# Expert phase start-up: constant loads divided between two semaphores, first z load moved to the front, weight splitting moved into the second lead-in period

A Trainium2 kernel in raw Bass, reviewed for correctness before it was run.

## The reference

~~~python
import numpy as np
import jax
import jax.numpy as jnp
def _softmax(x, axis=-1):
    return jax.nn.softmax(x, axis=axis)
def _gelu(x):
    return jax.nn.gelu(x, approximate=True)
def _silu(x):
    return jax.nn.silu(x)
def _sigmoid(x):
    return jax.nn.sigmoid(x)
def _layernorm(x, axis=-1, eps=1e-05):
    m = jnp.mean(x, axis=axis, keepdims=True)
    v = jnp.var(x, axis=axis, keepdims=True)
    return (x - m) / jnp.sqrt(v + eps)
def _scatter_add(tgt, idx, src, axis=0):
    return tgt.at[idx].add(src)
def _segment_sum(src, seg, n):
    return jax.ops.segment_sum(src, seg, n)
kernel_name = 'mk_seq_postln_d1_jaxref_r4_a01e9a'
def setup_inputs(seed: int=0):
    np.random.seed(seed)
    _w = jnp.asarray
    def _L0_attn_setup():
        import jax, jax.numpy as jnp
        import numpy as np
        from jax import lax
        B, S, D = (8, 256, 256)
        DH = D // 2
        H = 8
        DK = DH // H
        DFF = 4 * D
        ALPHA, BETA = (0.1, 0.1)
        EPS = 1e-05
        PARAM_SPECS = [('wq1', (DH, DH)), ('bq1', (DH,)), ('wk1', (DH, DH)), ('bk1', (DH,)), ('wv1', (DH, DH)), ('bv1', (DH,)), ('wo1', (DH, DH)), ('bo1', (DH,)), ('wq2', (DH, DH)), ('bq2', (DH,)), ('wk2', (DH, DH)), ('bk2', (DH,)), ('wv2', (DH, DH)), ('bv2', (DH,)), ('wo2', (DH, DH)), ('bo2', (DH,)), ('g1', (DH,)), ('be1', (DH,)), ('g2', (DH,)), ('be2', (DH,)), ('w_ff1', (DFF, D)), ('b_ff1', (DFF,)), ('w_ff2', (D, DFF)), ('b_ff2', (D,)), ('g_ff', (D,)), ('be_ff', (D,))]
        def layernorm(x, g, b):
            m = jnp.mean(x, axis=-1, keepdims=True)
            v = jnp.mean(jnp.square(x - m), axis=-1, keepdims=True)
            return (x - m) * lax.rsqrt(v + EPS) * g + b
        def mha(xin, wq, bq, wk, bk, wv, bv, wo, bo):
            b, s, _ = xin.shape
            q = (xin @ wq.T + bq).reshape(b, s, H, DK)
            k = (xin @ wk.T + bk).reshape(b, s, H, DK)
            v = (xin @ wv.T + bv).reshape(b, s, H, DK)
            scores = jnp.einsum('bshd,bthd->bhst', q, k) * (1.0 / np.sqrt(DK).astype(np.float32))
            a = jax.nn.softmax(scores, axis=-1)
            o = jnp.einsum('bhst,bthd->bshd', a, v).reshape(b, s, DH)
            return o @ wo.T + bo
        def holt(x, alpha, beta):
            x0 = x[:, 0]
            def step(carry, xt):
                level, trend = carry
                nl = alpha * xt + (1.0 - alpha) * (level + trend)
                nt = beta * (nl - level) + (1.0 - beta) * trend
                return ((nl, nt), nl)
            _, lv = lax.scan(step, (x0, jnp.zeros_like(x0)), jnp.swapaxes(x[:, 1:], 0, 1))
            return jnp.concatenate([x0[:, None], jnp.swapaxes(lv, 0, 1)], axis=1)
        key = jax.random.key(seed)
        inp = {'x': jax.random.normal(jax.random.fold_in(key, 0), (B, S, D), jnp.float32)}
        for i, (name, shape) in enumerate(PARAM_SPECS):
            k = jax.random.fold_in(key, i + 1)
            if name.startswith('g'):
                inp[name] = jnp.ones(shape, jnp.float32)
            elif name.startswith('b'):
                inp[name] = jnp.zeros(shape, jnp.float32)
            else:
                inp[name] = jax.random.normal(k, shape, jnp.float32) * 0.02
        return inp
    _L0_attn_in = _L0_attn_setup()
    def _L0_ffn_setup():
        import jax, jax.numpy as jnp
        import numpy as np
        E = 16
        K = 4
        NG = 4
        TG = 2
        SCALE = 2.5
        NORM_TOPK = True
        H = 256
        I = 128
        SH_I = I * 2
        B, S = (2, 512)
        key = jax.random.key(seed)
        ks = jax.random.split(key, 9)
        def w(k, shape, fan_in):
            return jax.random.normal(k, shape, jnp.float32) * (1.0 / np.sqrt(fan_in))
        return {'hidden_states': jax.random.normal(ks[0], (B, S, H), jnp.float32), 'gate_w': w(ks[1], (E, H), H), 'gate_bias': jnp.zeros((E,), jnp.float32), 'Wg': w(ks[2], (E, I, H), H), 'Wu': w(ks[3], (E, I, H), H), 'Wd': w(ks[4], (E, H, I), I), 'Ws_g': w(ks[5], (SH_I, H), H), 'Ws_u': w(ks[6], (SH_I, H), H), 'Ws_d': w(ks[7], (H, SH_I), SH_I)}
    _L0_ffn_in = _L0_ffn_setup()
    _d = {'L0_attn_x': _L0_attn_in['x'], 'L0_attn_wq1': _L0_attn_in['wq1'], 'L0_attn_bq1': _L0_attn_in['bq1'], 'L0_attn_wk1': _L0_attn_in['wk1'], 'L0_attn_bk1': _L0_attn_in['bk1'], 'L0_attn_wv1': _L0_attn_in['wv1'], 'L0_attn_bv1': _L0_attn_in['bv1'], 'L0_attn_wo1': _L0_attn_in['wo1'], 'L0_attn_bo1': _L0_attn_in['bo1'], 'L0_attn_wq2': _L0_attn_in['wq2'], 'L0_attn_bq2': _L0_attn_in['bq2'], 'L0_attn_wk2': _L0_attn_in['wk2'], 'L0_attn_bk2': _L0_attn_in['bk2'], 'L0_attn_wv2': _L0_attn_in['wv2'], 'L0_attn_bv2': _L0_attn_in['bv2'], 'L0_attn_wo2': _L0_attn_in['wo2'], 'L0_attn_bo2': _L0_attn_in['bo2'], 'L0_attn_g1': _L0_attn_in['g1'], 'L0_attn_be1': _L0_attn_in['be1'], 'L0_attn_g2': _L0_attn_in['g2'], 'L0_attn_be2': _L0_attn_in['be2'], 'L0_attn_w_ff1': _L0_attn_in['w_ff1'], 'L0_attn_b_ff1': _L0_attn_in['b_ff1'], 'L0_attn_w_ff2': _L0_attn_in['w_ff2'], 'L0_attn_b_ff2': _L0_attn_in['b_ff2'], 'L0_attn_g_ff': _L0_attn_in['g_ff'], 'L0_attn_be_ff': _L0_attn_in['be_ff'], 'L0_ffn_gate_w': _L0_ffn_in['gate_w'], 'L0_ffn_gate_bias': _L0_ffn_in['gate_bias'], 'L0_ffn_Wg': _L0_ffn_in['Wg'], 'L0_ffn_Wu': _L0_ffn_in['Wu'], 'L0_ffn_Wd': _L0_ffn_in['Wd'], 'L0_ffn_Ws_g': _L0_ffn_in['Ws_g'], 'L0_ffn_Ws_u': _L0_ffn_in['Ws_u'], 'L0_ffn_Ws_d': _L0_ffn_in['Ws_d']}
    _x0 = _d['L0_attn_x']
    _d['L0_attn_x'] = jax.random.normal(jax.random.fold_in(jax.random.key(seed), 1), (4, 2048, 256), dtype=_x0.dtype)
    del _x0
    return _d
def reference(L0_attn_x, L0_attn_wq1, L0_attn_bq1, L0_attn_wk1, L0_attn_bk1, L0_attn_wv1, L0_attn_bv1, L0_attn_wo1, L0_attn_bo1, L0_attn_wq2, L0_attn_bq2, L0_attn_wk2, L0_attn_bk2, L0_attn_wv2, L0_attn_bv2, L0_attn_wo2, L0_attn_bo2, L0_attn_g1, L0_attn_be1, L0_attn_g2, L0_attn_be2, L0_attn_w_ff1, L0_attn_b_ff1, L0_attn_w_ff2, L0_attn_b_ff2, L0_attn_g_ff, L0_attn_be_ff, L0_ffn_gate_w, L0_ffn_gate_bias, L0_ffn_Wg, L0_ffn_Wu, L0_ffn_Wd, L0_ffn_Ws_g, L0_ffn_Ws_u, L0_ffn_Ws_d):
    def _L0_attn_ref(x, wq1, bq1, wk1, bk1, wv1, bv1, wo1, bo1, wq2, bq2, wk2, bk2, wv2, bv2, wo2, bo2, g1, be1, g2, be2, w_ff1, b_ff1, w_ff2, b_ff2, g_ff, be_ff):
        import jax, jax.numpy as jnp
        import numpy as np
        from jax import lax
        B, S, D = (8, 256, 256)
        DH = D // 2
        H = 8
        DK = DH // H
        DFF = 4 * D
        ALPHA, BETA = (0.1, 0.1)
        EPS = 1e-05
        PARAM_SPECS = [('wq1', (DH, DH)), ('bq1', (DH,)), ('wk1', (DH, DH)), ('bk1', (DH,)), ('wv1', (DH, DH)), ('bv1', (DH,)), ('wo1', (DH, DH)), ('bo1', (DH,)), ('wq2', (DH, DH)), ('bq2', (DH,)), ('wk2', (DH, DH)), ('bk2', (DH,)), ('wv2', (DH, DH)), ('bv2', (DH,)), ('wo2', (DH, DH)), ('bo2', (DH,)), ('g1', (DH,)), ('be1', (DH,)), ('g2', (DH,)), ('be2', (DH,)), ('w_ff1', (DFF, D)), ('b_ff1', (DFF,)), ('w_ff2', (D, DFF)), ('b_ff2', (D,)), ('g_ff', (D,)), ('be_ff', (D,))]
        def layernorm(x, g, b):
            m = jnp.mean(x, axis=-1, keepdims=True)
            v = jnp.mean(jnp.square(x - m), axis=-1, keepdims=True)
            return (x - m) * lax.rsqrt(v + EPS) * g + b
        def mha(xin, wq, bq, wk, bk, wv, bv, wo, bo):
            b, s, _ = xin.shape
            q = (xin @ wq.T + bq).reshape(b, s, H, DK)
            k = (xin @ wk.T + bk).reshape(b, s, H, DK)
            v = (xin @ wv.T + bv).reshape(b, s, H, DK)
            scores = jnp.einsum('bshd,bthd->bhst', q, k) * (1.0 / np.sqrt(DK).astype(np.float32))
            a = jax.nn.softmax(scores, axis=-1)
            o = jnp.einsum('bhst,bthd->bshd', a, v).reshape(b, s, DH)
            return o @ wo.T + bo
        def holt(x, alpha, beta):
            x0 = x[:, 0]
            def step(carry, xt):
                level, trend = carry
                nl = alpha * xt + (1.0 - alpha) * (level + trend)
                nt = beta * (nl - level) + (1.0 - beta) * trend
                return ((nl, nt), nl)
            _, lv = lax.scan(step, (x0, jnp.zeros_like(x0)), jnp.swapaxes(x[:, 1:], 0, 1))
            return jnp.concatenate([x0[:, None], jnp.swapaxes(lv, 0, 1)], axis=1)
        xh = x[:, :, :DH]
        x1 = layernorm(xh + mha(xh, wq1, bq1, wk1, bk1, wv1, bv1, wo1, bo1), g1, be1)
        xs = holt(x, ALPHA, BETA)
        xsh = xs[:, :, :DH]
        x2 = layernorm(xsh + mha(xsh, wq2, bq2, wk2, bk2, wv2, bv2, wo2, bo2), g2, be2)
        y = jnp.concatenate([x1, x2], axis=-1)
        y_ff = jax.nn.relu(y @ w_ff1.T + b_ff1) @ w_ff2.T + b_ff2
        return layernorm(y + y_ff, g_ff, be_ff)
    def _L0_ffn_ref(hidden_states, gate_w, gate_bias, Wg, Wu, Wd, Ws_g, Ws_u, Ws_d):
        import jax, jax.numpy as jnp
        import numpy as np
        E = 16
        K = 4
        NG = 4
        TG = 2
        SCALE = 2.5
        NORM_TOPK = True
        H = 256
        I = 128
        SH_I = I * 2
        B, S = (2, 512)
        x = hidden_states
        b, s, h = x.shape
        n = b * s
        xf = x.reshape(n, h)
        logits = xf @ gate_w.T
        scores = jax.nn.sigmoid(logits)
        sfc = scores + gate_bias
        epg = E // NG
        grp = sfc.reshape(n, NG, epg)
        g_scores = jax.lax.top_k(grp, 2)[0].sum(-1)
        _, gidx = jax.lax.top_k(g_scores, TG)
        gmask = jax.nn.one_hot(gidx, NG, dtype=sfc.dtype).sum(1)
        emask = jnp.repeat(gmask, epg, axis=1)
        masked = jnp.where(emask > 0, sfc, -jnp.inf)
        _, topk_idx = jax.lax.top_k(masked, K)
        topk_w = jnp.take_along_axis(scores, topk_idx, axis=1)
        if K > 1 and NORM_TOPK:
            topk_w = topk_w / (topk_w.sum(-1, keepdims=True) + 1e-20)
        topk_w = topk_w * SCALE
        cw = (jax.nn.one_hot(topk_idx, E, dtype=topk_w.dtype) * topk_w[..., None]).sum(1)
        hg = jnp.einsum('nh,eih->nei', xf, Wg)
        hu = jnp.einsum('nh,eih->nei', xf, Wu)
        act = jax.nn.silu(hg) * hu
        y = jnp.einsum('nei,ne,ehi->nh', act, cw, Wd)
        shared = jax.nn.silu(xf @ Ws_g.T) * (xf @ Ws_u.T) @ Ws_d.T
        y = y + shared
        return (x + y.reshape(b, s, h)).astype(hidden_states.dtype)
    x = L0_attn_x
    x = _layernorm(x + _L0_attn_ref(x, L0_attn_wq1, L0_attn_bq1, L0_attn_wk1, L0_attn_bk1, L0_attn_wv1, L0_attn_bv1, L0_attn_wo1, L0_attn_bo1, L0_attn_wq2, L0_attn_bq2, L0_attn_wk2, L0_attn_bk2, L0_attn_wv2, L0_attn_bv2, L0_attn_wo2, L0_attn_bo2, L0_attn_g1, L0_attn_be1, L0_attn_g2, L0_attn_be2, L0_attn_w_ff1, L0_attn_b_ff1, L0_attn_w_ff2, L0_attn_b_ff2, L0_attn_g_ff, L0_attn_be_ff), axis=-1)
    x = _layernorm(x + _L0_ffn_ref(x, L0_ffn_gate_w, L0_ffn_gate_bias, L0_ffn_Wg, L0_ffn_Wu, L0_ffn_Wd, L0_ffn_Ws_g, L0_ffn_Ws_u, L0_ffn_Ws_d), axis=-1)
    return x
_drawn_inputs = setup_inputs
def setup_inputs(seed=0):
    import zlib
    import numpy as np
    out = dict(_drawn_inputs(seed))
    spreads = {'L0_attn_bq1': (0.0, 0.8),
     'L0_attn_bk1': (0.0, 0.8),
     'L0_attn_bv1': (0.0, 0.1),
     'L0_attn_bo1': (0.0, 0.1),
     'L0_attn_bq2': (0.0, 0.8),
     'L0_attn_bk2': (0.0, 0.8),
     'L0_attn_bv2': (0.0, 0.1),
     'L0_attn_bo2': (0.0, 0.1),
     'L0_attn_g1': (1.0, 0.2),
     'L0_attn_be1': (0.0, 0.1),
     'L0_attn_g2': (1.0, 0.2),
     'L0_attn_be2': (0.0, 0.1),
     'L0_attn_b_ff1': (0.0, 0.1),
     'L0_attn_b_ff2': (0.0, 0.1),
     'L0_attn_g_ff': (1.0, 0.2),
     'L0_attn_be_ff': (0.0, 0.1),
     'L0_ffn_gate_bias': (0.0, 0.1)}
    factors = {'L0_attn_wq1': 8.0,
     'L0_attn_wk1': 8.0,
     'L0_attn_wv1': 8.0,
     'L0_attn_wq2': 8.0,
     'L0_attn_wk2': 8.0,
     'L0_attn_wv2': 4.414}
    for name, (base, spread) in spreads.items():
        noise = np.random.default_rng([zlib.crc32(name.encode()), seed]).standard_normal(out[name].shape)
        drawn = base * np.exp(spread * noise) if base else spread * noise
        out[name] = jnp.asarray(drawn.astype(out[name].dtype))
    for name, factor in factors.items():
        out[name] = (out[name] * factor).astype(out[name].dtype)
    return out
~~~

## The kernel before

This version passed the check below.

Parts that the change does not touch are left out, as marked.

~~~python
import concourse.bass as bass
from concourse import mybir
from contextlib import ExitStack
F32 = mybir.dt.float32
BF16 = mybir.dt.bfloat16
ALU = mybir.AluOpType
ACT = mybir.ActivationFunctionType
AX = mybir.AxisListType
B, S, D = 4, 2048, 256
DH = D // 2
H, DK = 8, 16
T = 128
C = 512
NCH = S // C
NT = S // T
TC = C // T
G = 4
PAIRS = 2 * B
ALPHA, BETA, EPS = 0.1, 0.1, 1e-5
PERIODS = 2 * NCH
STEPS = NT
RING = 3
# ... lines 23 to 52 left out
JOB, JOBS = ring_jobs()
assert JOBS % RING == 0
RUN_IN = ([("qk", w, c) for c in range(NCH) for w in range(2)] + [("v", t, 4) for t in range(0, NT, 4)]
# ... lines 56 to 58 left out
Q_PART = (0, 0, 1, 0, 1, 2)
K_PART = (0, 1, 0, 2, 1, 0)
STACK = 2 * len(Q_PART) * G
COPIES = 4
ROWS = DK * len(Q_PART)
def attention(nc, x_tok, x_feat, holt_in, holt_state, holt_out, holt_carry, x0_rows,
              w_pairs, bias_qk, bias_v, bias_o, identity, xT_pairs, xN_pairs, z_pairs):
    with ExitStack() as ctx:
        sb = lambda name, shape, dt=F32: ctx.enter_context(nc.sbuf_tensor(name, shape, dt))
        sem = lambda name: ctx.enter_context(nc.semaphore(name))
# ... lines 69 to 85 left out
        max_scratch = nc.dram_tensor("max_scratch", [2, G * TC, T], BF16, kind="Internal").ap()
        o_raw = sb("o_raw", [T, C])
        o_tok = sb("o_tok", [T, NT, DH])
        with ExitStack() as early:
            hb = lambda name, shape: early.enter_context(nc.sbuf_tensor(name, shape, F32))
# ... lines 91 to 106 left out
        p_exp = [ctx.enter_context(nc.psum_tensor(f"p_exp{i}", [T, 2, C], F32)) for i in range(2)]
        p_ring = [ctx.enter_context(nc.psum_tensor(f"p_ring{i}", [128, C], F32)) for i in range(RING)]
        p_av = ctx.enter_context(nc.psum_tensor("p_av", [128, C], F32))
# ... lines 110 to 134 left out
        FIN = [p for p in range(PERIODS) if finishes(p)]
# ... lines 136 to 143 left out
        def _(sp):
# ... lines 145 to 162 left out
            def load_res(n, i, pair, c, f):
                sp.wait_ge(res_ready, n * len(FIN) + f + 1)
                sp.dma_start(res[i][:, :, :], xN_pairs[pair, c * C:(c + 1) * C, :].rearrange("(t p) f -> p t f", p=T)
                             ).then_inc(res_loaded, 16)
# ... lines 167 to 172 left out
            sp.sem_inc(res_ready, 2)
            sp.dma_start(ident[:, :], identity).then_inc(once, 16)
            load_qkv(0, x_feat[0, :, :])
            load_o(0)
            for dst, src in [(lout[:, :, :], holt_out), (carry[:, :], holt_carry), (first[:, :], x0_rows),
                             (lin[:, :], holt_in), (lstate[:, :, :], holt_state)] + [
                                 (hx[:, :, b, :], x_tok[b, :, 0:DH].rearrange("(c t) f -> t c f", t=T)) for b in range(B)]:
                sp.dma_start(dst, src).then_inc(holt_loaded, 16)
            sp.wait_ge(ones_set, 4)
            sp.wait_ge(parts_ready, 2 * NCH)
# ... lines 183 to 218 left out
        def _(pe):
# ... lines 220 to 229 left out
            def max_rows(n, job, done):
                bank = ring_bank(n, job)
                pe.wait_ge(max_neg, done)
                nc.tensor.transpose(bank[0:G * TC, 0:T], mneg[:, :], ident[:, :]).then_inc(ring_full, 1)
            def project_qk(n, job, which, c):
                bank = ring_bank(n, job)
# ... lines 236 to 419 left out
        def _(dve):
# ... lines 421 to 525 left out
            take_features(PAIRS, 1)
            add_residual(PAIRS, 2, 0, PAIRS * len(FIN), 2 * PAIRS + 1)
        @block.gpsimd
        def _(pool):
            def split(n, job, which, i, c, done):
                parts = qk_part[which]
                cols = slice(c * C, (c + 1) * C)
                pool.wait_ge(ring_read, ring_of(n, job) + 1)
                pool.sem_inc(pool_passed, 1)
                nc.gpsimd.tensor_copy(parts[0][:, cols], qk_f[i % 2][:, :]).then_inc(split_step, 1)
                pool.wait_ge(split_step, 3 * done + 1)
                nc.gpsimd.tensor_tensor(rest[:, :], qk_f[i % 2][:, :], parts[0][:, cols], ALU.subtract
                                        ).then_inc(split_step, 1)
                pool.wait_ge(split_step, 3 * done + 2)
                pool.sem_inc(pool_passed, 1)
                nc.gpsimd.tensor_copy(parts[1][:, cols], rest[:, :]).then_inc(split_step, 1)
                pool.wait_ge(split_step, 3 * done + 3)
                nc.gpsimd.tensor_tensor(parts[2][:, cols], rest[:, :], parts[1][:, cols], ALU.subtract
                                        ).then_inc(parts_ready, 1)
                pool.wait_ge(parts_ready, done + 1)
            def place_values(g, done):
                pool.sem_inc(pool_passed, 1)
                nc.gpsimd.tensor_copy(va[:, :, g * G:(g + 1) * G, 0:DK],
                                      vs[:, :, g * G * DK:(g + 1) * G * DK].rearrange("p t (h d) -> p t h d", h=G)
                                      ).then_inc(v_copied, 1)
            def bias_residual(i, done, loads, last):
                pool.wait_ge(res_loaded, 16 * (done + 1))
                pool.wait_ge(ring_read, last)
                pool.wait_ge(o_loaded, 32 * loads)
                nc.gpsimd.tensor_tensor(res_b[:, :, :], res[i][:, :, :],
                                        bo[:, :].rearrange("p (o f) -> p o f", o=1).broadcast_to([T, TC, DH]), ALU.add
                                        ).then_inc(res_ready, 1)
            fills = [(ks[0][ROWS:ROWS + 2, :, :], 1.0), (ks[1][ROWS:ROWS + 2, :, :], 1.0), (va[:, :, :, :], 1.0),
                     (o_tok[:, :, :], 0.0)]
            for i, (dst, value) in enumerate(fills):
                nc.gpsimd.memset(dst, value).then_inc(ones_set, 1)
                pool.wait_ge(ones_set, i + 1)
            nc.gpsimd.memset(o_raw[:, :], 1.0).then_inc(o_raw_ready, 1)
            pool.wait_ge(o_raw_ready, 1)
            copies = [(xT_pairs[0:B, :, :], x_feat), (xT_pairs[2 * B:2 * B + 1, :, :], x_feat[0:1, :, :]),
                      (xN_pairs[1:1 + B, :, :], x_tok[:, :, 0:DH]), (xN_pairs[0:1, :, :], x_tok[0:1, :, 0:DH])]
            assert len(copies) == COPIES
            for dst, src in copies:
                pool.dma_start(dst, src).then_inc(copied, 16)
            pool.wait_ge(ring_read, 2 * NCH + NT // 4)
            place_values(0, 0)
            def residual_of(n, p):
                f = FIN.index(p)
                before = JOB[FIN[f - 1], 6, "project"] - (JOBS if f == 0 else 0)
                bias_residual(f % 2, n * len(FIN) + f, n + 1 if p == 0 else n + 2, ring_of(n, before) + 1)
            with pool.Fori(0, PAIRS) as n:
                residual_of(n, 0)
                pool.wait_ge(o_raw_ready, n * PERIODS + 1)
                place_values(1, 2 * n + 1)
                pool.wait_ge(stacked, 16 * STACK * (2 * n + 2))
                for p in (2, 3):
                    for k in range(STEPS):
                        for e in extras(p, k):
                            if e[0] == "qk":
                                i = 2 * e[2] + e[1]
                                split(n, JOB[(p, k) + e], e[1], i, e[2], 2 * NCH * n + 2 * NCH + i)
                pool.wait_ge(summed, step_of(n, NCH, 0))
                place_values(0, 2 * n + 2)
                for p in FIN[1:]:
                    residual_of(n, p)
            residual_of(PAIRS, 0)
F32R = mybir.dt.float32r
CHUNKS = B * NCH
DFF, E, TOPK, NG, TOPG, ROUTED_SCALE = 1024, 16, 4, 4, 2, 2.5
EG = E // NG
NF = DFF // 128
NX = E + 2
UNITS = NF + NX
KC = D // 128
CW = 2
FIRST, LOOP_FIRST, LOOP_TURNS = -2, 1, 6
BIG = 3e38
SLOT = dict(f_turn=2, f_add=3, f_scale=4, f_norm=6,
            r_turn=10, r_add=11, r_scale=12, r_norm=12,
            s_add=13, s_scale=13, s_norm=13, h_turn=15, h_take=15, gate=17, gate_take=17, gate_exp=17,
            route_groups=17, route_experts=19, route_weights=22, cw_turn=24, cw_take=24,
            z_stats=16, z_scale=17, z_norm=20, y_turn=22, y_take=22)
TURNS = [("f", 0), ("f", 1), ("r", 0), ("r", 1), ("h", 0), ("h", 1), ("gate", 0), ("y", 0), ("y", 1), ("cw", 0)]
LAG = 2
V_LINKS = 55
class Period:
    def __init__(self, i, turn=None):
        self.i, self.turn = i, turn
        self.prev = i >= 1
        self.experts = i >= 0
        self.next = 0 <= i + 1 < CHUNKS
        self.next2 = i + 2 < CHUNKS
        self.units = (list(range(NF)) if self.next else []) + (list(range(NF, UNITS)) if self.experts else [])
        self.carried = self.prev and self.next
        self.carries = self.experts and self.next2
        self.jobs = [j for j in TURNS if {"f": self.prev, "y": self.next2}.get(j[0], self.next)]
    def at(self, table):
        if self.turn is None:
            return table(self.i)
        return self.turn * (table(self.i + 2) - table(self.i)) + table(self.i)
    def num(self, plus=0):
        return self.at(lambda i: i + plus)
# ... lines 628 to 635 left out
def turns_before(i):
    return sum(len(Period(j).jobs) for j in range(FIRST, i))
def units_before(i):
    return sum(len(Period(j).units) for j in range(FIRST, i))
def run_periods(engine, period, chain=None):
    for i in range(FIRST, LOOP_FIRST):
        period(Period(i))
    with engine.Fori(0, LOOP_TURNS) as turn:
# ... lines 644 to 651 left out
class Count:
# ... lines 653 to 656 left out
    def leave(self, turns):
        assert self.n - self.start == self.per_turn, (self.n - self.start, self.per_turn)
        self.turn, self.n = None, self.start + turns * self.per_turn
    def next(self):
        self.n += 1
        return self.n if self.turn is None else self.turn * self.per_turn + self.n
def experts(nc, x_tok, z_pairs, ff1, ff2, gate_t, exp_g, exp_u, exp_d, ff_bias1, ff_bias2, affine, gate_bias,
            lower, identity, out):
    x_rows = x_tok.rearrange("b s f -> (b s) f")
    z_rows = z_pairs.rearrange("n s f -> (n s) f")
    out_rows = out.rearrange("b s f -> (b s) f")
    cw_scratch = nc.dram_tensor("cw_scratch", [2, E, C], F32, kind="Internal").ap()
    with ExitStack() as ctx:
        sb = lambda name, shape, dt=F32: ctx.enter_context(nc.sbuf_tensor(name, shape, dt))
        sem = lambda name: ctx.enter_context(nc.semaphore(name))
# ... lines 672 to 678 left out
        b2 = sb("bias2", [128, KC])
        aff = sb("affine", [T, 4, D])
        gb = sb("gate_b", [T, E])
        low = sb("lower", [T, E, E])
        low4 = sb("lower4", [T, NG, NG])
        ident = sb("ident2", [128, 128])
        power = sb("power", [T, 2 * TC])
        z = sb("z_in", [T, TC, D])
# ... lines 687 to 696 left out
        NORMS = "zrsf"
# ... lines 698 to 702 left out
        expo = sb("exp_neg", [T, TC * E])
        score = sb("score", [T, TC * E])
        biased = sb("biased", [T, TC * NG, EG])
        pair_sum = sb("pair_sums", [T, TC * NG, 6])
        gscore = sb("group_score", [T, TC, NG])
        gcmp = [sb(f"group_cmp{i}", [T, TC, NG, NG]) for i in range(2)]
        grank = sb("group_rank", [T, TC * NG])
        gpen = sb("group_penalty", [T, TC * NG])
        masked = sb("masked", [T, TC * NG, EG])
        erank = sb("expert_rank", [T, TC * E])
        wsel = sb("w_selected", [T, TC, E])
        wsum = sb("w_sum", [T, TC])
        cw = sb("cw_tok", [T, TC, E])
        cwT = sb("cw_feat", [E, C])
        ecmp = [b_[:, :].rearrange("p (t i j) -> p t i j", t=TC, i=E) for b_ in (turned, x)]
        p_unit = [ctx.enter_context(nc.psum_tensor(f"p_unit{i}", [128, 2, C], F32)) for i in range(2)]
        p_acc = ctx.enter_context(nc.psum_tensor("p_acc", [128, KC, C], F32))
        p_ring = [ctx.enter_context(nc.psum_tensor(f"p_turn{i}", [128, C], F32)) for i in range(2)]
        const_loaded, raw_loaded = sem("const_loaded"), [sem(f"raw_loaded{i}") for i in range(2)]
        hi_made, lo_made, power_set = sem("w_hi_made"), sem("w_lo_made"), sem("power_set")
        ring_full, ring_read = sem("turn_full"), sem("turn_read")
        up_done, silu_done, weighted, operand = sem("up_done"), sem("silu_done"), sem("weighted"), sem("operand")
        product_made, down_done, ff_taken, sum_taken = sem("product_made"), sem("down_done"), sem("ff_taken"), sem("sum_taken")
        z_loaded, x_loaded = sem("z_loaded"), sem("x_loaded")
        cw_ready, cw_stored = sem("cw_ready"), sem("cw_stored")
        cw_loaded = [sem(f"cw_loaded{i}") for i in range(2)]
        var_ready = {k: sem(f"{k}_var_ready") for k in NORMS}
        scale_ready = {k: sem(f"{k}_scale_ready") for k in NORMS}
        y_ready, h_ready, gate_exped = sem("y_ready"), sem("h_ready"), sem("gate_exped")
        f_ready, f_stored = sem("f_ready"), sem("f_stored")
        v_step = sem("v_step")
        v_passed, s_passed = sem("v_passed"), sem("s_passed")
        block = ctx.enter_context(nc.Block())
        STAGE = 2 * TC * D
        pieces = [(gate_t, gw, 0, KC * E)] + [(src, dst, a, min(STAGE, NX * D - a))
                                              for src, dst in ((exp_g, wg), (exp_u, wu), (exp_d, wd))
                                              for a in range(0, NX * D, STAGE)]
        staging = [h[:, :, :, :].rearrange("p a t f -> p (a t f)"), cwb[:, :, :, :].rearrange("p a e c -> p (a e c)")]
        @block.sync
        def _(sp):
            def load_z(c):
                for half in range(2):
                    row = c * C + (1 + B * half) * S
                    sp.dma_start(z[:, :, half * DH:(half + 1) * DH],
                                 z_rows[bass.ds(row, C), :].rearrange("(t p) f -> p t f", p=T)).then_inc(z_loaded, 16)
            def load_x(c):
                row = c * C
                sp.dma_start(x[:, :], x_rows[bass.ds(row, C), :].rearrange("(t p) f -> p t f", p=T)).then_inc(x_loaded, 16)
            def store(c):
                row = c * C
                sp.wait_ge(f_ready, c + 1)
                sp.dma_start(out_rows[bass.ds(row, C), :].rearrange("(t p) f -> p t f", p=T), fin[:, :, :]
                             ).then_inc(f_stored, 16)
            consts = ((w1[:, :, :], ff1), (w2[:, :, :], ff2), (b1[:, :], ff_bias1), (b2[:, :], ff_bias2),
                      (aff[:, :, :], affine), (gb[:, :], gate_bias), (low[:, :, :], lower),
                      (low4[:, :, :], lower[:, 0:NG, 0:NG]), (ident[:, :], identity))
            for dst, src in consts:
                sp.dma_start(dst, src).then_inc(const_loaded, 16)
            sp.sem_inc(f_stored, 16)
            for k, (src, _, a, n) in enumerate(pieces):
                if k >= 2:
                    sp.wait_ge(lo_made, k - 1)
                sp.dma_start(staging[k % 2][:, 0:n], src[:, a:a + n]).then_inc(raw_loaded[k % 2], 16)
            def period(P):
                if P.i == FIRST:
                    load_z(0)
                if P.next:
                    if P.i >= 0:
                        sp.wait_ge(cw_ready, P.num(1))
                    load_x(P.num(1))
                for e in range(0, E, CW):
                    if P.experts:
                        if P.i > 0 or e >= 2 * CW:
                            sp.wait_ge(weighted, P.at(lambda i: i * E) + e - CW)
                        sp.dma_start(cwb[:, e // CW % 2, :, :], cw_scratch[P.i % 2:P.i % 2 + 1, e:e + CW, :].broadcast_to([128, CW, C])
                                     ).then_inc(cw_loaded[e // CW % 2], 16)
                    if e == 2 * CW and P.next2 and P.i > FIRST:
                        sp.wait_ge(ring_read, P.ring("r", 1) + 1)
                        load_z(P.num(2))
                    if e == 4 * CW and P.prev:
                        store(P.num(-1))
                if P.next:
                    sp.wait_ge(ring_read, P.ring("cw") + 1)
                    sp.dma_start(cw_scratch[(P.i + 1) % 2, :, :], cwT[:, :]).then_inc(cw_stored, 16)
# ... lines 787 to 792 left out
        def _(pe):
            def exact(dst, lhs, rhs, start, stop):
                nc.tensor.matmul(dst, lhs[0], rhs[0], start=start, stop=False)
                nc.tensor.matmul(dst, lhs[0], rhs[1], start=False, stop=False)
                return nc.tensor.matmul(dst, lhs[1], rhs[0], start=False, stop=stop)
            def bank_of(P, job, j=0):
                idx = P.ring(job, j)
# ... lines 800 to 802 left out
            def turn_sums(P, job):
                for j in range(2):
                    bank = bank_of(P, job, j)
                    for t in range(2):
                        for f in range(KC):
                            tok = (2 * j + t) * T
                            last = nc.tensor.transpose(bank[:, t * D + f * 128:t * D + (f + 1) * 128],
                                                       turned[:, f * C + tok:f * C + tok + T], ident[:, :])
                    last.then_inc(ring_full, 1)
            def turn_tokens(P, job, src):
                for j in range(2):
                    bank = bank_of(P, job, j)
                    for t in range(TC):
                        last = nc.tensor.transpose(bank[:, t * T:(t + 1) * T], src[:, t, j * 128:(j + 1) * 128],
                                                   ident[:, :])
                    last.then_inc(ring_full, 1)
            def up(P, u):
                side = P.side(u)
                if P.units.index(u) >= LAG and u - LAG < NF or P.i == 0 and u < LAG:
                    pe.wait_ge(operand, P.unit(u) - 1)
                elif P.experts:
                    pe.wait_ge(product_made, P.at(lambda i: i * NX) + (u - NF if u >= NF else u) - 1)
                if u in (0, NF):
                    pe.wait_ge(ring_read, P.at(turns_before))
                if u < NF:
                    for k in range(KC):
                        last = nc.tensor.matmul(p_unit[side][:, 0, :], w1[:, k, u * 128:(u + 1) * 128], yT[:, k, :],
                                                start=(k == 0), stop=(k == KC - 1))
                else:
                    e = u - NF
                    for i, ws in enumerate((wg, wu)):
                        for k in range(KC):
                            cols = slice(e * D + k * 128, e * D + (k + 1) * 128)
                            last = exact(p_unit[side][:, i, :], [w_[:, cols] for w_ in ws],
                                         [p_[:, k, :] for p_ in hT[P.i % 2]], k == 0, k == KC - 1)
                last.then_inc(up_done, 1)
            def down(P, u):
                side = P.side(u)
                pe.wait_ge(operand, P.unit(u) + 1)
                if u == 0 and P.prev:
                    pe.wait_ge(sum_taken, P.num())
# ... lines 844 to 857 left out
            def steps(P, u):
# ... lines 859 to 867 left out
                if P.next and u == SLOT["gate"]:
                    if P.i < 0:
                        pe.wait_ge(lo_made, 1)
                    pe.wait_ge(ring_read, P.ring("h", 1) + 1)
                    bank = bank_of(P, "gate")
# ... lines 873 to 880 left out
                if P.next and u == SLOT["cw_turn"]:
                    pe.wait_ge(cw_ready, P.num(2))
                    bank = bank_of(P, "cw")
                    for t in range(TC):
                        last = nc.tensor.transpose(bank[0:E, t * T:(t + 1) * T], cw[:, t, :], ident[:, :])
                    last.then_inc(ring_full, 1)
            def period(P):
                behind = []
                if P.carried:
                    last_period = Period(P.i - 1, P.turn)
                    behind = [(last_period, UNITS - 2), (last_period, UNITS - 1)]
                for u in range(UNITS):
                    if u in P.units:
                        if P.i == 0 and u == NF:
                            pe.wait_ge(lo_made, len(pieces))
                        up(P, u)
                        behind.append((P, u))
                    while len(behind) > (LAG if u in P.units else 0):
                        down(*behind.pop(0))
                    steps(P, u)
                if not P.carries:
                    for unit in behind:
                        down(*unit)
            pe.wait_ge(const_loaded, 9 * 16)
            run_periods(pe, period)
            pe.wait_ge(sum_taken, CHUNKS)
            turn_sums(Period(CHUNKS), "f")
        @block.scalar
        def _(act):
            act.wait_ge(const_loaded, 9 * 16)
            for k, (_, dst, a, n) in enumerate(pieces):
                act.wait_ge(raw_loaded[k % 2], 16 * (k // 2 + 1))
                nc.scalar.activation(dst[0][:, a:a + n], staging[k % 2][:, 0:n], ACT.Copy).then_inc(hi_made, 1)
            def period(P):
                for u in range(UNITS):
                    if u in P.units and u >= NF:
                        act.wait_ge(up_done, P.unit(u) + 1)
                        if P.next and u < NF + 2:
                            act.wait_ge(down_done, P.unit(u) - 1)
                        else:
                            act.wait_ge(operand, P.unit(u) - 1)
                        side = P.side(u)
                        nc.scalar.activation(gated[side][:, :], p_unit[side][:, 0, :], ACT.Silu).then_inc(silu_done, 1)
                    if P.next and u == NF + 1:
                        act.wait_ge(down_done, P.unit(NF - 1) + 1)
                        if P.prev:
                            act.wait_ge(ring_full, P.ring("f", 1) + 1)
                        for f in range(KC):
                            last = nc.scalar.activation(turned[:, f * C:(f + 1) * C], p_acc[:, f, :], ACT.Identity,
                                                        bias=b2[:, f:f + 1])
                        last.then_inc(ff_taken, 1)
                    if P.next and u == SLOT["gate_exp"]:
                        act.wait_ge(ring_read, P.ring("gate") + 1)
                        nc.scalar.activation(expo[:, :], logit[:, :], ACT.Exp, scale=-1.0).then_inc(gate_exped, 1)
                if P.experts:
                    act.wait_ge(down_done, P.unit(UNITS - 1) + 1)
                    if P.next:
                        act.wait_ge(cw_ready, P.num(2))
                    elif P.prev:
                        act.wait_ge(ring_full, P.ring("f", 1) + 1)
                    nc.scalar.activation(turned[:, :].rearrange("p (k c) -> p k c", k=KC), p_acc[:, :, :], ACT.Copy
                                         ).then_inc(sum_taken, 1)
            run_periods(act, period)
        @block.vector
        def _(dve):
# ... lines 946 to 952 left out
            def statistics(k, rows):
                n = len(rows)
                for i, row in enumerate(rows):
                    last = nc.vector.bn_stats(stats[k][:, i, :], row)
                link(last)
# ... lines 958 to 963 left out
            def normalise(k, rows, c):
                dve.wait_ge(scale_ready[k], c + 1)
                for i, row in enumerate(rows):
                    last = nc.vector.tensor_scalar(row, row, mv[k][:, i, 0:1], scale[k][:, i:i + 1],
                                                   ALU.subtract, ALU.mult)
                return last
            def normalise_affine(k, rows, factors, shifts, c):
                dve.wait_ge(scale_ready[k], c + 1)
                for i, row in enumerate(rows):
                    last = nc.vector.scalar_tensor_tensor(out=row, in0=row, scalar=mv[k][:, i, 0:1], in1=factors[i % len(factors)],
                                                          op0=ALU.subtract, op1=ALU.mult)
                link(last)
                for i, row in enumerate(rows):
                    last = nc.vector.scalar_tensor_tensor(out=row, in0=row, scalar=scale[k][:, i:i + 1], in1=shifts[i % len(shifts)],
                                                          op0=ALU.mult, op1=ALU.add)
                return last
            tiles = lambda buf: [buf[:, t, :] for t in range(TC)]
            halves = [z[:, t, f * DH:(f + 1) * DH] for t in range(TC) for f in range(2)]
            def take_unit(P, u):
# ... lines 983 to 1001 left out
                nc.vector.tensor_tensor(act_lo[side][:, :], gated[side][:, :], act_hi[side][:, :].bitcast(F32),
                                        ALU.subtract).then_inc(operand, 1)
            def route_groups():
                link(nc.vector.tensor_scalar(expo[:, :], expo[:, :], 1.0, None, ALU.add))
                link(nc.vector.reciprocal(score[:, :], expo[:, :]))
                link(nc.vector.tensor_tensor(biased[:, :, :].rearrange("p (t g) e -> p t (g e)", t=TC),
                                             score[:, :].rearrange("p (t e) -> p t e", t=TC),
                                             gb[:, :].rearrange("p (o e) -> p o e", o=1).broadcast_to([T, TC, E]), ALU.add))
                for a, b_, at in ((slice(0, 2), slice(2, 4), slice(0, 2)), (slice(0, 3, 2), slice(1, 4, 2), slice(2, 4)),
                                  (slice(0, 1), slice(3, 4), slice(4, 5)), (slice(1, 2), slice(2, 3), slice(5, 6))):
# ... lines 1012 to 1023 left out
                link(nc.vector.tensor_scalar(gpen[:, :], grank[:, :], -1.0, BIG, ALU.add, ALU.mult))
                spread = lambda v: v[:, :].rearrange("p (g o) -> p g o", o=1).broadcast_to([T, TC * NG, EG])
                link(nc.vector.tensor_tensor(masked[:, :, :], biased[:, :, :], spread(grank), ALU.mult))
                link(nc.vector.tensor_tensor(masked[:, :, :], masked[:, :, :], spread(gpen), ALU.add))
            def route_experts():
# ... lines 1029 to 1033 left out
                link(nc.vector.tensor_tensor(ecmp[1], ecmp[1],
                                             low[:, :, :].rearrange("p (o i) j -> p o i j", o=1).broadcast_to([T, TC, E, E]), ALU.mult))
            def route_weights():
                link(nc.vector.tensor_tensor(ecmp[0], ecmp[0], ecmp[1], ALU.add))
# ... lines 1038 to 1046 left out
            def steps(P, u):
# ... lines 1048 to 1062 left out
                if P.next and u == SLOT["r_norm"]:
                    link(normalise_affine("r", tiles(h[:, hp, :, :]), [aff[:, 2, :]], [aff[:, 3, :]], P.num(1)))
                if P.next and u == SLOT["s_add"]:
                    dve.wait_ge(x_loaded, 16 * P.num(2))
# ... lines 1067 to 1071 left out
                if P.next and u == SLOT["h_take"]:
                    for j in range(2):
                        bank = full(P, "h", j)
                        link(nc.vector.tensor_copy(hT[hp][0][:, j, :], bank[:, :]))
                        nc.vector.tensor_tensor(hT[hp][1][:, j, :], bank[:, :], hT[hp][0][:, j, :].bitcast(F32),
                                                ALU.subtract).then_inc(ring_read, 1)
                if P.next and u == SLOT["gate_take"]:
                    nc.vector.tensor_copy(logit[:, :], full(P, "gate")[:, 0:TC * E]).then_inc(ring_read, 1)
# ... lines 1080 to 1082 left out
                if P.next2 and u == SLOT["z_norm"]:
                    of_half = lambda j: [aff[:, j, f * DH:(f + 1) * DH] for f in range(2)]
                    normalise_affine("z", halves, of_half(0), of_half(1), P.num(2)).then_inc(y_ready, 1)
                if P.next2 and u == SLOT["y_take"]:
# ... lines 1087 to 1091 left out
                if P.next and u == SLOT["route_experts"]:
                    route_experts()
                if P.next and u == SLOT["route_weights"]:
                    route_weights()
                if P.next and u == SLOT["cw_take"]:
                    if P.i >= 0:
                        dve.wait_ge(cw_stored, 16 * P.num(1))
                    nc.vector.tensor_copy(cwT[:, :], full(P, "cw")[0:E, :]).then_inc(ring_read, 1)
            def add_final(P):
                for j in range(2):
                    bank = full(P, "f", j)
                    last = nc.vector.scalar_tensor_tensor(
                        out=fin[:, 2 * j:2 * j + 2, :].rearrange("p t f -> p (t f)"),
                        in0=h[:, (P.i - 1) % 2, 2 * j:2 * j + 2, :].rearrange("p t f -> p (t f)"), scalar=2.0,
                        in1=bank[:, :], op0=ALU.mult, op1=ALU.add)
                    last.then_inc(ring_read, 1)
                dve.wait_ge(ring_read, P.ring("f", 1) + 1)
                statistics("f", tiles(fin))
            def period(P):
                for u in range(UNITS):
                    if u in P.units:
                        take_unit(P, u)
                    steps(P, u)
            dve.wait_ge(const_loaded, 9 * 16)
            for k, (_, dst, a, n) in enumerate(pieces):
                dve.wait_ge(hi_made, k + 1)
                nc.vector.tensor_tensor(dst[1][:, a:a + n], staging[k % 2][:, 0:n], dst[0][:, a:a + n].bitcast(F32),
                                        ALU.subtract).then_inc(lo_made, 1)
            run_periods(dve, period, count)
            last_period = Period(CHUNKS)
            dve.wait_ge(f_stored, 16 * CHUNKS)
            add_final(last_period)
            normalise("f", tiles(fin), CHUNKS - 1).then_inc(f_ready, 1)
        @block.gpsimd
        def _(pool):
            def inverse_root(k, n, c):
                pool.wait_ge(var_ready[k], c + 1)
                nc.gpsimd.tensor_tensor(scale[k][:, 0:n], var_eps[k][:, 0:n], power[:, 0:n], ALU.pow
                                        ).then_inc(scale_ready[k], 1)
            nc.gpsimd.memset(power[:, :], -0.5).then_inc(power_set, 1)
            pool.wait_ge(power_set, 1)
            pool.wait_ge(const_loaded, 9 * 16)
            def steps(P, u):
                if P.prev and u == SLOT["f_scale"]:
                    inverse_root("f", TC, P.num(-1))
                if P.next and u == SLOT["r_scale"]:
                    inverse_root("r", TC, P.num(1))
                if P.next and u == SLOT["s_scale"]:
                    inverse_root("s", TC, P.num(1))
                if P.next2 and u == SLOT["z_scale"]:
                    inverse_root("z", 2 * TC, P.num(2))
            def period(P):
                for u in range(UNITS):
                    if u in P.units and NF <= u < NF + E:
                        e, side = u - NF, P.side(u)
                        pool.wait_ge(silu_done, P.at(lambda i: i * NX) + e + 1)
                        pool.wait_ge(cw_loaded[e // CW % 2], 16 * (P.at(lambda i: i * E // (2 * CW)) + e // (2 * CW) + 1))
                        nc.gpsimd.tensor_tensor(gated[side][:, :], gated[side][:, :], cwb[:, e // CW % 2, e % CW, :],
                                                ALU.mult).then_inc(weighted, 1)
                    steps(P, u)
            run_periods(pool, period)
            inverse_root("f", TC, CHUNKS - 1)
def build(nc, a, out):
    xT_pairs = nc.dram_tensor("xT_pairs", [PAIRS + 1, DH, S], F32, kind="Internal").ap()
    xN_pairs = nc.dram_tensor("xN_pairs", [PAIRS + 1, S, DH], F32, kind="Internal").ap()
    z_pairs = nc.dram_tensor("z_pairs", [PAIRS + 1, S, DH], F32, kind="Internal").ap()
    attention(nc, a["x_tok"], a["x_feat"], a["holt_in"], a["holt_state"], a["holt_out"], a["holt_carry"], a["x0_rows"],
              a["w_pairs"], a["bias_qk"], a["bias_v"], a["bias_o"], a["identity"], xT_pairs, xN_pairs, z_pairs)
    experts(nc, a["x_tok"], z_pairs, a["ff1"], a["ff2"], a["gate_t"], a["exp_g"], a["exp_u"], a["exp_d"],
            a["ff_bias1"], a["ff_bias2"], a["affine"], a["gate_bias"], a["lower"], a["identity"], out)
def holt_constants():
    import numpy as np
# ... lines 1164 to 1181 left out
def kernel(**inputs):
# ... lines 1183 to 1198 left out
    arrays = {
# ... lines 1200 to 1206 left out
        "bias_o": np.stack([every(att(f"bo{a}")) for a in branch]),
        "identity": np.eye(128, dtype=np.float32),
        "ff1": half(att("w_ff1").T),
        "ff2": att("w_ff2").T.reshape(NF, 128, D).transpose(1, 0, 2),
# ... lines 1211 to 1215 left out
        "ff_bias2": att("b_ff2").reshape(KC, 128).T,
        "affine": every(np.stack([np.concatenate([att("g1"), att("g2")]), np.concatenate([att("be1"), att("be2")]),
                                  att("g_ff"), att("be_ff")])),
        "gate_bias": every(f["ffn_gate_bias"]),
# ... lines 1220 to 1223 left out
    ap = {k: nc.dram_tensor("in_" + k, v.shape, mybir.dt.from_np(v.dtype), kind="ExternalInput").ap()
          for k, v in arrays.items()}
    out = nc.dram_tensor("out", (B, S, D), F32, kind="ExternalOutput").ap()
# ... lines 1227 to 1230 left out
~~~

## The change

The change shortens the start of the expert phase. The first chunk of z is loaded first, then, under `norm_loaded`, the two constants that its normalisation and transposes need (`aff`, `ident`), so period -2 can start while the other seven constants and the weight pieces are still arriving. The vector engine's hi/lo weight split, formerly a prologue, is interleaved into period -1, one piece per `u` from 0 to 9, the first eight of them with its feed-forward units. Each engine then waits for `const_loaded` only where it first needs one of the remaining constants.

~~~diff
--- before.py
+++ after.py
@@ -605,8 +605,9 @@
             s_add=13, s_scale=13, s_norm=13, h_turn=15, h_take=15, gate=17, gate_take=17, gate_exp=17,
             route_groups=17, route_experts=19, route_weights=22, cw_turn=24, cw_take=24,
             z_stats=16, z_scale=17, z_norm=20, y_turn=22, y_take=22)
 TURNS = [("f", 0), ("f", 1), ("r", 0), ("r", 1), ("h", 0), ("h", 1), ("gate", 0), ("y", 0), ("y", 1), ("cw", 0)]
+CONSTS = 7
 LAG = 2
 V_LINKS = 55
 class Period:
     def __init__(self, i, turn=None):
@@ -717,8 +718,9 @@
         ecmp = [b_[:, :].rearrange("p (t i j) -> p t i j", t=TC, i=E) for b_ in (turned, x)]
         p_unit = [ctx.enter_context(nc.psum_tensor(f"p_unit{i}", [128, 2, C], F32)) for i in range(2)]
         p_acc = ctx.enter_context(nc.psum_tensor("p_acc", [128, KC, C], F32))
         p_ring = [ctx.enter_context(nc.psum_tensor(f"p_turn{i}", [128, C], F32)) for i in range(2)]
+        norm_loaded = sem("norm_loaded")
         const_loaded, raw_loaded = sem("const_loaded"), [sem(f"raw_loaded{i}") for i in range(2)]
         hi_made, lo_made, power_set = sem("w_hi_made"), sem("w_lo_made"), sem("power_set")
         ring_full, ring_read = sem("turn_full"), sem("turn_read")
         up_done, silu_done, weighted, operand = sem("up_done"), sem("silu_done"), sem("weighted"), sem("operand")
@@ -752,21 +754,22 @@
                 row = c * C
                 sp.wait_ge(f_ready, c + 1)
                 sp.dma_start(out_rows[bass.ds(row, C), :].rearrange("(t p) f -> p t f", p=T), fin[:, :, :]
                              ).then_inc(f_stored, 16)
+            load_z(0)
+            for dst, src in ((aff[:, :, :], affine), (ident[:, :], identity)):
+                sp.dma_start(dst, src).then_inc(norm_loaded, 16)
             consts = ((w1[:, :, :], ff1), (w2[:, :, :], ff2), (b1[:, :], ff_bias1), (b2[:, :], ff_bias2),
-                      (aff[:, :, :], affine), (gb[:, :], gate_bias), (low[:, :, :], lower),
-                      (low4[:, :, :], lower[:, 0:NG, 0:NG]), (ident[:, :], identity))
+                      (gb[:, :], gate_bias), (low[:, :, :], lower), (low4[:, :, :], lower[:, 0:NG, 0:NG]))
+            assert len(consts) == CONSTS
             for dst, src in consts:
                 sp.dma_start(dst, src).then_inc(const_loaded, 16)
             sp.sem_inc(f_stored, 16)
             for k, (src, _, a, n) in enumerate(pieces):
                 if k >= 2:
                     sp.wait_ge(lo_made, k - 1)
                 sp.dma_start(staging[k % 2][:, 0:n], src[:, a:a + n]).then_inc(raw_loaded[k % 2], 16)
             def period(P):
-                if P.i == FIRST:
-                    load_z(0)
                 if P.next:
                     if P.i >= 0:
                         sp.wait_ge(cw_ready, P.num(1))
                     load_x(P.num(1))
@@ -821,8 +824,10 @@
                 if P.units.index(u) >= LAG and u - LAG < NF or P.i == 0 and u < LAG:
                     pe.wait_ge(operand, P.unit(u) - 1)
                 elif P.experts:
                     pe.wait_ge(product_made, P.at(lambda i: i * NX) + (u - NF if u >= NF else u) - 1)
+                if P.i == FIRST + 1 and u == 0:
+                    pe.wait_ge(const_loaded, CONSTS * 16)
                 if u in (0, NF):
                     pe.wait_ge(ring_read, P.at(turns_before))
                 if u < NF:
                     for k in range(KC):
@@ -900,15 +905,14 @@
                     steps(P, u)
                 if not P.carries:
                     for unit in behind:
                         down(*unit)
-            pe.wait_ge(const_loaded, 9 * 16)
+            pe.wait_ge(norm_loaded, 2 * 16)
             run_periods(pe, period)
             pe.wait_ge(sum_taken, CHUNKS)
             turn_sums(Period(CHUNKS), "f")
         @block.scalar
         def _(act):
-            act.wait_ge(const_loaded, 9 * 16)
             for k, (_, dst, a, n) in enumerate(pieces):
                 act.wait_ge(raw_loaded[k % 2], 16 * (k // 2 + 1))
                 nc.scalar.activation(dst[0][:, a:a + n], staging[k % 2][:, 0:n], ACT.Copy).then_inc(hi_made, 1)
             def period(P):
@@ -921,8 +925,10 @@
                             act.wait_ge(operand, P.unit(u) - 1)
                         side = P.side(u)
                         nc.scalar.activation(gated[side][:, :], p_unit[side][:, 0, :], ACT.Silu).then_inc(silu_done, 1)
                     if P.next and u == NF + 1:
+                        if P.i == FIRST + 1:
+                            act.wait_ge(const_loaded, CONSTS * 16)
                         act.wait_ge(down_done, P.unit(NF - 1) + 1)
                         if P.prev:
                             act.wait_ge(ring_full, P.ring("f", 1) + 1)
                         for f in range(KC):
@@ -1106,18 +1112,23 @@
                         in1=bank[:, :], op0=ALU.mult, op1=ALU.add)
                     last.then_inc(ring_read, 1)
                 dve.wait_ge(ring_read, P.ring("f", 1) + 1)
                 statistics("f", tiles(fin))
+            def split_weights(k):
+                _, dst, a, n = pieces[k]
+                dve.wait_ge(hi_made, k + 1)
+                nc.vector.tensor_tensor(dst[1][:, a:a + n], staging[k % 2][:, 0:n], dst[0][:, a:a + n].bitcast(F32),
+                                        ALU.subtract).then_inc(lo_made, 1)
             def period(P):
+                if P.i == FIRST + 1:
+                    dve.wait_ge(const_loaded, CONSTS * 16)
                 for u in range(UNITS):
                     if u in P.units:
                         take_unit(P, u)
+                    if P.i == FIRST + 1 and u < len(pieces):
+                        split_weights(u)
                     steps(P, u)
-            dve.wait_ge(const_loaded, 9 * 16)
-            for k, (_, dst, a, n) in enumerate(pieces):
-                dve.wait_ge(hi_made, k + 1)
-                nc.vector.tensor_tensor(dst[1][:, a:a + n], staging[k % 2][:, 0:n], dst[0][:, a:a + n].bitcast(F32),
-                                        ALU.subtract).then_inc(lo_made, 1)
+            dve.wait_ge(norm_loaded, 2 * 16)
             run_periods(dve, period, count)
             last_period = Period(CHUNKS)
             dve.wait_ge(f_stored, 16 * CHUNKS)
             add_final(last_period)
@@ -1129,9 +1140,8 @@
                 nc.gpsimd.tensor_tensor(scale[k][:, 0:n], var_eps[k][:, 0:n], power[:, 0:n], ALU.pow
                                         ).then_inc(scale_ready[k], 1)
             nc.gpsimd.memset(power[:, :], -0.5).then_inc(power_set, 1)
             pool.wait_ge(power_set, 1)
-            pool.wait_ge(const_loaded, 9 * 16)
             def steps(P, u):
                 if P.prev and u == SLOT["f_scale"]:
                     inverse_root("f", TC, P.num(-1))
                 if P.next and u == SLOT["r_scale"]:
~~~

## The check

The check is the build for the chip, then a run in the instruction-level simulator with its race detector on. The run must end, and the outputs must be finite and agree with the reference within bounds. The ways it can end:

A. it passes
B. a data race: two accesses to the same memory (SBUF, PSUM or DRAM) that nothing orders, a PSUM bank conflict among them
C. a semaphore race: a wait that different increments can meet, or an increment or clear that is not ordered with a wait and can change what the wait sees
D. deadlock or hang: instructions wait on each other for ever, whether the build finds the cycle, the simulator stops, or the run times out
E. NaN or inf turns up in an output or on the way
F. wrong values: finite, but they differ from the reference by more than the check allows
G. a read of memory that was never written or still holds another tile's data, or an access out of bounds
H. the build refuses the kernel: no space, an operand or instruction that the hardware rules do not allow, or a check of the builder such as low-precision accumulation
I. the chip stops the program with an error

## The review, before the run

**Deadlock, the main new risk.** `pieces` has 1 + 3·3 = 10 entries: NX·D = 4608 is cut into 2048, 2048 and 512.

- SP holds piece k until `lo_made >= k - 1`, so piece 9 needs `split_weights(7)`, now at u=7 of DVE's period -1.
- Until then SP cannot reach `load_x(0)`, and ACT cannot leave its `hi_made` loop.
- DVE must therefore get to u=7 of period -1 without either of them.

Period -2 has no units and only the z and y work. It needs `z_loaded` (now SP's first DMAs), `norm_loaded`, Pool's `inverse_root` and PE's transposes. Pool's start now depends only on its own `power_set`.

In period -1, units 0..7 pass between PE and DVE through `up_done`, `operand` and `down_done`. ACT's visible code has no part in units below NF. The f slots need `P.prev`, which is false, and the first r slot is 10. ACT's `ff_taken` needs `down_done` of unit 7, so it could not have been a precondition of `take_unit(7)` before the change either.

`split_weights(u)` needs ACT's piece u, hence `lo_made >= u - 1`, which means split u-2. That is already done. No cycle is found. `load_x(0)` is first needed at slot 13, and the second z load at slot 16.

**Constant counts.** `consts` has w1, w2, b1, b2, gb, low and low4: 7·16 = 112, matching `CONSTS * 16`. `norm_loaded` gets 2·16 = 32. Every wait takes the full total, so sharing a semaphore among DMAs in flight is safe.

**First use of each constant.**
- PE uses `ident` in period -2, after `norm_loaded`. It uses w1 and w2 from period -1 u=0, after the new wait in `up`.
- DVE uses `aff` in period -2, after `norm_loaded`. It uses b1, gb, low and low4 from period -1, after the wait at the top of `period`.
- ACT uses only b2, at u = NF+1 of period -1, behind its new wait.
- Pool reads no constant DMA, so dropping its wait is harmless.

**Staging in `h` and `cwb`.** A reload of either half waits for split k-2, which itself waited for `hi_made`, so ACT's read is covered too. `raw_loaded[k % 2]` never has two loads in flight. `cwb` is next written in SP's period 0, after the wait on `ring_read` for period -1's "cw" turn. DVE issues that take at u=24, long after split 9 at u=9. Pool does not read `cwb` before period 0.

**Least trusted place.** Piece 8 (2048 columns) fills all of `h`. DVE reads it at u=8, and the residual add writes `h` from u=11. Before the change, the linked work of period -2 lay between the two. Now only split 9 does, and no visible wait proves `lo_made >= 9` before the write.

This is a write after a read on one engine. DVE queues are strict FIFO, per the Trainium skill ("TensorE: Matmul & The Clock Gate"), and the later write cannot overtake the earlier instruction's reads. The same-engine hazard measured in "VectorE: DVE Perf Modes" is read after write, which does not occur here. The DMA and ACT accesses to `h` are ordered before the add through `raw_loaded` and `hi_made`. A detector that demands a semaphore even for this case would report it.

**Weights at PE.** The gate waits for `lo_made >= 1` at u=17. The first expert unit in period 0 waits for `len(pieces)`. Hi parts are covered because each lo inc follows `hi_made`.

**z.** `load_z(0)` is issued once, since the old call is removed. Later z loads still wait for the r turn. The final z stores of the attention phase were not ordered by anything in the moved section, so moving the load forward drops no visible ordering.

**Loop bookkeeping.** `FIRST + 1` matches only the Python period -1. `split_weights` makes no `link`, so `V_LINKS` is unaffected. One more semaphore and no new SBUF or PSUM are needed. Arithmetic is unchanged.

Chances: A 70%, B 15%, C 4%, D 5%, E 1%, F 2%, G 1%, H 1%, I 1%.
Forecast: A

## The result

The version failed with a data race.

~~~text
RaceCondition: Single-core race (core 0)
WRITE(h_tok) without proper synchronization with prior op READ(h_tok) which is DVE instruction #4816, but this WRITE is only synchronized with DVE instructions through #4815.
Prior Instruction I-14798 : DVE TensorTensor wait:S[w_hi_made]>=9 out=[dt.float32r@w_d1_set+2048:[[4608, 128], [1, 2048]]] in=[dt.float32@h_tok_set:[[2048, 128], [1, 2048]], dt.float32@w_d0_set+2048:[[4608, 128], [1, 2048]]] op=AluOpType.subtract  update:S[w_lo_made]++1
Current Instruction I-14802 : DVE TensorTensor wait:S[turn_full]>=3 out=[dt.float32@h_tok_set:[[2048, 128], [1, 512]]] in=[dt.float32@p_turn0_set:[[512, 128], [1, 512]], dt.float32@z_in_set:[[1024, 128], [1, 512]]] op=AluOpType.add  update:S[turn_read]++1
~~~

## The repair

A later version passed the same check. Against the failing version:

~~~diff
--- before.py
+++ after.py
@@ -1120,18 +1120,20 @@
                                         ALU.subtract).then_inc(lo_made, 1)
             def period(P):
                 if P.i == FIRST + 1:
                     dve.wait_ge(const_loaded, CONSTS * 16)
                 for u in range(UNITS):
                     if u in P.units:
                         take_unit(P, u)
                     if P.i == FIRST + 1 and u < len(pieces):
                         split_weights(u)
+                        if u == len(pieces) - 1:
+                            dve.wait_ge(lo_made, len(pieces))
                     steps(P, u)
             dve.wait_ge(norm_loaded, 2 * 16)
             run_periods(dve, period, count)
             last_period = Period(CHUNKS)
             dve.wait_ge(f_stored, 16 * CHUNKS)
             add_final(last_period)
             normalise("f", tiles(fin), CHUNKS - 1).then_inc(f_ready, 1)
         @block.gpsimd
         def _(pool):
~~~

## Why

**The two accesses.** The tool's prior instruction waits for `w_hi_made` >= 9, reads all 2048 columns of `h_tok` and writes `w_d1` from column 2048. That is `split_weights(8)`. `pieces` holds the gate weights and then three cuts each of `wg`, `wu` and `wd`, so piece 8 is `wd` from column 2048 with n = 2048. Since 8 % 2 is 0, it is staged in `staging[0]`, a view of `h`.

The current instruction adds a turn bank to z into the first 512 columns of `h_tok`, after `turn_full` >= 3. Period -2 has only the two "y" turns, so the third turn is ("r", 0) of period -1. This is the residual add at `r_add=11`. It is a write after a read, with both instructions on the vector engine.

**Why nothing orders them.** The changed loop issues split 8 at u = 8, split 9 at u = 9 and the add at u = 11. Each split signals its end with `.then_inc(lo_made, 1)`, so a wait for `lo_made` >= 9 ahead of the add would order it after split 8. A wait for the completion of a later vector instruction should do so too, and split 9, which also signals `lo_made`, is the only later one visible before the add. The visible waits on `lo_made` are these:
- SP uses `sp.wait_ge(lo_made, k - 1)`, whose largest value is 8, for piece 9.
- PE uses `pe.wait_ge(lo_made, 1)` for the gate turn.
- PE uses `pe.wait_ge(lo_made, len(pieces))` only in period 0.

**Where "through #4815" comes from.** Piece 9 is loaded only once `lo_made` has reached 8, that is, once split 7 has finished. ACT converts piece 9, and DVE waits for `hi_made` >= 10 before split 9. Split 7's completion thus comes back to DVE, and split 8's does not.

The wait on `turn_full` adds no more: ACT reaches `ff_taken` of period -1 only after its own ten conversions, which rest on the same `lo_made` >= 8. So #4816 is split 8, and #4815 is most likely split 7. The second identification is inferred, because some DVE lines are left out.

**Why the earlier version passed.** There all ten splits came before `run_periods`. Period -2's normalisation work followed, including a `link` inside `statistics` and one inside `normalise_affine`, before the add of period -1. The body of `link` is left out; its use and the semaphore `v_step` suggest that it waits for its own instruction to complete. Interleaving the splits into period -1 put that work before split 8 instead of after it.

**The repair.** After `split_weights(9)` at u = 9 it adds

`if u == len(pieces) - 1:` / `dve.wait_ge(lo_made, len(pieces))`

DVE now waits until its own ten splits have completed, before `steps(P, 9)` and so before the add at u = 11. Only splits increment `lo_made`, ten times in all, so the value 10 means that split 8's read is over. The wait cannot block for ever: split 9 is already issued and its `hi_made` wait already met.

It is a real ordering edge, not a suppression, and a later version with it passed the same check. It also covers split 9's read of `cwb`. The repair has no unrelated lines. The new `norm_loaded`, `CONSTS` and moved `load_z(0)` lines have no part in the fault and stay as they were.

**Not settled.** The three instructions numbered between the two are not identified. A wait for `lo_made` >= 9 just before the add should remove this report too; not run.

## On a chip

Harm on a chip is unlikely but not shown. The Trainium skill ("VectorE: DVE Perf Modes") measures stale data for a read after a write with no wait between two consecutive vector instructions, and says that one intervening vector instruction removes it; here the order is a write after a read, and split 9 lies between. The page reports no test of this order, and no chip run is shown.

## The review in hindsight

The review found the exact place. Under "Least trusted place" it names piece 8 filling `h`, the read at u=8, the write at u=11, and that "no visible wait proves `lo_made >= 9` before the write". It also saw that period -2's linked work no longer lay in between. That is the cause in the report, yet it forecast A and gave B 15%.

The step that went wrong is letting the forecast rest on "DVE queues are strict FIFO … and the later write cannot overtake the earlier instruction's reads". It assumed that queue order closes a same-engine write after read. The check's race detector asks for a completion the engine has waited for or an explicit drain, and the review wrote the consequence itself: "A detector that demands a semaphore even for this case would report it."

The code hinted at that rule. In attention's `split`, the last instruction reads `rest`, and `pool.wait_ge(parts_ready, done + 1)` follows it on the same engine before the next split overwrites `rest`. With no wait for `lo_made` >= 9 or 10 ahead of the add, that reading points to B.

## What to carry to other kernels

When work moves from a prologue into a loop, look for every wait that used to fall between its last read and the next write of each borrowed buffer, and count whether one still does. With this race detector, program order on one vector queue does not order a write after a read: a wait that proves that the reading instruction has completed, or an explicit drain, must come between. Check the largest value that any wait ordered before the write takes on the reader's semaphore, and whether the completion of a later instruction of the same queue is waited for instead; here the value was 8 where 9 was needed.
